# A change to a kernel

A Trainium2 kernel in raw Bass. Each change is traced through the code before it is run; then its result is given, and at the end why.

## The inputs

The reference program's inputs, by name, type and shape:

~~~text
x: float32 [6250, 128]
src: int32 [200000]
dst: int32 [200000]
edge_attr_32: float32 [200000, 32]
L0_gnn_W1: float32 [128, 128]
L0_gnn_b1: float32 [128]
L0_gnn_W2: float32 [128, 128]
L0_gnn_b2: float32 [128]
L1_gnn_W1: float32 [160, 128]
L1_gnn_b1: float32 [128]
L1_gnn_W2: float32 [256, 128]
L1_gnn_b2: float32 [128]
~~~

## The kernel

This version passes the check below. Parts that the changes do not touch are left out, as marked.

~~~python
from contextlib import ExitStack
import concourse.bass as bass
from concourse import mybir
F32 = mybir.dt.float32
BF16 = mybir.dt.bfloat16
F16 = mybir.dt.float16
I32 = mybir.dt.int32
ALU = mybir.AluOpType
ACT = mybir.ActivationFunctionType
AX = mybir.AxisListType
P = 128
N = 6250
E = 200000
D = 128
DE = 32
GB = 4
NG = 13
NB = GB * NG
NP = NB * P
GN = GB * P
TC = 4
CE = TC * P
SLOTS = 8
HALF = SLOTS // 2
NCH = 392
NT = NCH * TC
EP = NT * P
TURNS = NCH // SLOTS
CR = 98
CQ = NCH // CR
CT = CE * CQ // P
HT = 8
HSTEPS = NT // (2 * HT)
W = 8
STRIP = 256
SW = STRIP // W
STRIPS = 16
NW = STRIPS * SW
SEG = 8
SEGS = SW // SEG
BANKS = 4
UNIT = 6
ROW = 16
FIRST_VISITS = (59, 26, 20, 17, 15, 14, 13, 12, 11, 11, 10, 10, 10, 9, 9, 9, 9, 8, 8, 8, 8, 8, 7, 7, 7, 7, 7, 7, 7, 7, 7, 6)
RUNS = (((2, 6), (2, 5)), ((2, 5), (2, 4)), ((4, 4),), ((4, 4),)) + 7 * (((4, 3),),) + 4 * (((4, 2),),)
TURN_AFTER = {(0, 0): 0, (0, 2): 1} | {(s, SW // SEG - 1): s + 1 for s in range(1, STRIPS)}
SB = (N + P - 1) // P
KEYS = W * SB
VISITS = list(FIRST_VISITS) + [k for runs in RUNS for n, k in runs for _ in range(n * SEG)]
VB = (sum(VISITS) + P - 1) // P
EDGE_ROWS = EP // ROW + max(VISITS) * (P // ROW)
PARTS = 3
MASKED = -1048576.0
EXACT = 256.0
EPS = 1e-5
assert NP >= N + P and EP >= E and NCH % SLOTS == 0 and NT % (2 * HT) == 0
assert STRIPS % 2 == 0 and len(VISITS) == NW and KEYS <= 512 and SB == 12 * SEGS + 1 and STRIP % P == 0
assert SEG % BANKS == 0
assert max(k for runs in RUNS for _, k in runs) <= UNIT
def build(nc, t, out):
    with ExitStack() as ctx:
        def sb(name, shape, dt=F32):
            return ctx.enter_context(nc.sbuf_tensor(name, shape, dt))
        def ps(name, shape):
            return ctx.enter_context(nc.psum_tensor(name, shape, F32))
        def sem(name):
            return ctx.enter_context(nc.semaphore(name))
        tables = [nc.dram_tensor(f"table{k}", (NP, D), F32, kind="Internal").ap() for k in range(3)]
        tiles_dram = nc.dram_tensor("tiles", (2, NT), I32, kind="Internal").ap()
        starts_dram = nc.dram_tensor("starts_of_nodes", (NP, 1), I32, kind="Internal").ap()
        own_dram = nc.dram_tensor("own", (P, NP), F32, kind="Internal").ap()
        counts_dram = nc.dram_tensor("counts", (STRIPS, P, SB * STRIP), BF16, kind="Internal").ap()
        consts = sb("consts", [P, 3 * P + KEYS + VB + 2 * SB])
        ident, iota, key_iota = consts[:, 0:P], consts[:, P:2 * P], consts[:, 2 * P:2 * P + KEYS]
        above = consts[:, 2 * P + KEYS:3 * P + KEYS]
        visit_key = consts[:, 3 * P + KEYS:3 * P + KEYS + VB]
        node_half = consts[:, 3 * P + KEYS + VB:3 * P + KEYS + VB + SB]
        minus_node = consts[:, 3 * P + KEYS + VB + SB:]
        iota_bf = sb("iota_bf", [P, P], BF16)
        ones = sb("ones", [P, P])
        zero_strip = sb("zero_strip", [P, STRIP], BF16)
        conv_w = sb("conv_w", [P, 2, D])
        conv_b = sb("conv_b", [P, 2])
        msg_w = sb("msg_w", [P, D])
        msg_b = sb("msg_b", [P, D])
        edge_w = sb("edge_w", [P, TC, D])
        upd_w = sb("upd_w", [P, 2, D])
        upd_b = sb("upd_b", [P, D])
        agg = sb("agg", [P, NP])
        count = sb("count", [P, NB])
        degree = sb("degree", [P, NB])
        dinv = sb("dinv", [P, NB])
        atleast1 = sb("atleast1", [P, NB])
        inv_count = sb("inv_count", [P, NB])
        region_a = sb("region_a", [P, SB * STRIP])
        region_b = sb("region_b", [P, NB * PARTS * D // 2])
        used = [0]
        def carve(columns, dt=F32):
            a = used[0]
            used[0] += columns
            assert used[0] <= SB * STRIP
            return region_a[:, a:a + columns].bitcast(dt)
        dst_i = carve(NT, I32)
        part_i = carve(NT, I32)
        dst_lo = carve(NT // 2, BF16)
        dst_hi = carve(NT // 2, BF16)
        hot_lo = carve(HT * P, BF16).rearrange("p (s t n) -> p s t n", s=2, t=HT)
        hot_hi = carve(HT * NB, BF16).rearrange("p (s t n) -> p s t n", s=2, t=HT)
        tile_min = carve(NT, I32)
        tile_max = carve(NT, I32)
        rows_i = carve(CQ * CE, I32)
        part_columns = region_a[:, VB * 2 * P:VB * 3 * P].bitcast(I32)
        assert VB * 3 * P <= 3 * NT + (HT * (P + NB))
        split_edges = region_a[:, 0:VB * 2 * P].rearrange("p (v k e) -> p v k e", v=VB, k=2)
        used[0] = 0
        counts = [carve(SB * STRIP // 2, BF16).rearrange("p (h d) -> p h d", h=SB) for _ in range(2)]
        used[0] = 0
        h2 = carve(NP)
        msgs = carve(2 * TC * D).rearrange("p (s d) -> p s d", s=2)
        attr = carve(SLOTS * P).rearrange("p (s d) -> p s d", s=SLOTS)
        parts = region_b[:].bitcast(BF16).rearrange("p (h k d) -> p h k d", h=NB, k=PARTS)
        visit_edges = region_a[:, VB * 3 * P:VB * 5 * P].bitcast(I32).rearrange("p (v k e) -> p v k e", v=VB, k=2)
# ... lines 123 to 139 left out
        upto = sb("upto", [1, NCH])
        row_min = sb("row_min", [P, CQ * TC], I32)
        row_max = sb("row_max", [P, CQ * TC], I32)
        before_dense = sb("before_dense", [P, 2])
        turns_i = sb("turns_i", [P, 4], I32)
# ... lines 145 to 147 left out
        judged = sb("judged", [1, 4])
        flag = sb("flag", [1, 1], I32)
        idx = sb("idx", [P, 2, HALF * TC], I32)
        rows = sb("rows", [P, SLOTS, TC * D])
        onehot = sb("onehot", [P, 2, TC, P])
        onehot_x = sb("onehot_x", [P, TC, P])
        iota_x = sb("iota_x", [P, P])
        iota_key = sb("iota_key", [P, KEYS], F16)
        hot_src = sb("hot_src", [P, 2, UNIT, P], BF16)
        hot_key = sb("hot_key", [P, 2, UNIT, KEYS], BF16)
        zero_bf = sb("zero_bf", [P, P], BF16)
        stats = sb("stats", [P, GB, 6])
        moments = sb("moments", [P, GB, 2])
        std = sb("std", [P, GB])
        rstd = sb("rstd", [P, GB])
        eps = sb("eps", [P, 1])
        degree_root = sb("degree_root", [P, NB])
        normed = sb("normed", [P, GB, D])
        feat = sb("feat", [P, GN])
        feat_agg = sb("feat_agg", [P, GN])
        scaled = sb("scaled", [P, GN])
        tab = sb("tab", [P, GB, D])
        rest = [onehot_x[:], onehot[:, 1]]
        def upper(a):
            return a.bitcast(BF16)[:, :, 1::2]
        rows_flat = rows[:].rearrange("p s c -> p (s c)")
        searched_out, greatest = rows_flat[:, 0:NT], rows_flat[:, NT:2 * NT]
        diag = onehot[:, 0]
        ps_sum = [ps("ps_sum0", [P, 512]), ps("ps_sum1", [P, 512])]
        ps_extra = ps("ps_extra", [P, 512])
        ps_pre = [ps("ps_pre0", [P, 512]), ps("ps_pre1", [P, 512])]
        ps_turn = ps("ps_turn", [P, 512])
        ps_node = ps("ps_node", [P, 512])
        ps_feat = ps("ps_feat", [P, 512])
        count_banks = [ps_pre[0], ps_pre[1], ps_turn, ps_extra]
        loaded = sem("loaded")
        setup_ready = sem("setup_ready")
        edge_w_loaded = sem("edge_w_loaded")
        rows_loaded = sem("rows_loaded")
        first_x_loaded = sem("first_x_loaded")
        rows_reduced = sem("rows_reduced")
        tiles_stored = sem("tiles_stored")
        tiles_loaded = sem("tiles_loaded")
        count_copied = sem("count_copied")
        before_ready = sem("before_ready")
        starts_ready = sem("starts_ready")
        mixed_ready = sem("mixed_ready")
        turns_ready = sem("turns_ready")
        searched = sem("searched")
        tiles_found = sem("tiles_found")
        node_tiles_gathered = sem("node_tiles_gathered")
        ends_loaded = sem("ends_loaded")
        per_node_ready = sem("per_node_ready")
        per_node_turned = sem("per_node_turned")
        starts_turned = sem("starts_turned")
        starts_int = sem("starts_int")
        starts_stored = sem("starts_stored")
        starts_gathered = sem("starts_gathered")
        visit_rows_ready = sem("visit_rows_ready")
        visits_gathered = sem("visits_gathered")
        visits_split = sem("visits_split")
        visits_turned = sem("visits_turned")
        visits_copied = sem("visits_copied")
        tables_ready = sem("tables_ready")
        dve_did = sem("dve_did")
        held = {e: sem(f"held_{e}") for e in ("dve", "act", "pool", "sp")}
        parts_split = sem("parts_split")
# ... lines 215 to 220 left out
        G = {k: sem(f"node_{k}") for k in (
            "stats", "moments", "std", "normed", "turned", "diag", "row", "scaled", "shifted", "back", "x1",
            "feat", "products", "tab", "tab_stored", "tab_free", "own_turned", "own", "part", "rest", "h2", "freed")}
        rstd_ready = sem("rstd_ready")
        x_loaded = sem("x_loaded")
        own_stored = sem("own_stored")
        own_restored = [sem("own_restored_0"), sem("own_restored_1")]
        C = {k: sem(f"count_{k}") for k in ("hot", "built", "evacuated", "stored_a", "stored_b", "loaded_a", "loaded_b")}
# ... lines 229 to 234 left out
        dense_done = sem("dense_done")
        def gather_sems(name, every=True, apart=HALF):
            gathered = [sem(f"gathered_{s}_{name}") for s in range(SLOTS // apart)]
            return {"every": every, "apart": apart, "gathered": gathered} | {k: sem(f"{k}_{name}") for k in (
                "idx_a", "idx_b", "onehot", "summed", "added",
                "x_onehot", "x_summed", "x_added")}
        shared_passes = [gather_sems(f"shared_{n}", False, 2) for n in range(2)]
        full_passes = [gather_sems(f"full_{n}") for n in range(2)]
        msg_pass = gather_sems("msg", True, 1)
        attr_loaded = [sem("attr_loaded_a"), sem("attr_loaded_b")]
        pre_ready = sem("pre_ready")
        msgs_ready = sem("msgs_ready")
        fin = {k: sem(f"fin_{k}") for k in ("copied", "multiplied", "free", "out", "out_free", "stored", "steps")}
        block = ctx.enter_context(nc.Block())
        N_LOADS = 11
        LAST = NB // GB
        def group(n, g):
            return g + n * NG
        def groups_ahead(engine, step):
            with engine.Fori(0, NG - 1) as g:
                step(g, g + 1)
            step(NG - 1, None)
        def turn_at(first, i):
            return i if isinstance(first, int) else (first + i).with_bounds(min_val=0, max_val=TURNS - 1)
        SEARCHES = [range(q * SB // 4, (q + 1) * SB // 4) for q in range(4)]
        def mixed_of(engine):
            engine.wait_ge(mixed_ready, 1)
            return engine.value_load(mixed_i[0:1, 0:1], min_val=0, max_val=1)
        def units_of(k):
            return [min(UNIT, k - j) for j in range(0, k, UNIT)]
        def each_segment(segment, begins, ends):
            unit = 0
            for strip in range(STRIPS):
                begins(strip)
                for seg in range(SEGS):
                    windows = []
                    for w in range(strip * SW + seg * SEG, strip * SW + seg * SEG + SEG):
                        windows.append((w, unit, VISITS[w]))
                        unit += len(units_of(VISITS[w]))
                    segment(strip, seg, windows)
                ends(strip)
        def visits_upto(w):
            return sum(VISITS[:w])
        @block.sync
        def _(sp):
            sp.dma_start(rows_i[0:CR, :], t["dst_rows"].rearrange("r q e -> r (q e)")).then_inc(rows_loaded, 16)
            sp.dma_start(dst_i, t["dst_t"]).then_inc(loaded, 16)
            sp.dma_start(consts[:], t["consts"]).then_inc(loaded, 16)
            sp.dma_start(visit_plan[:], t["visit_plan"]).then_inc(loaded, 16)
            for n in range(2):
                sp.dma_start(conv_w[:, n], t[f"L0_gnn_W{n + 1}"]).then_inc(loaded, 16)
                sp.dma_start(conv_b[:, n:n + 1], t[f"L0_gnn_b{n + 1}"].rearrange("(p a) -> p a", a=1)).then_inc(loaded, 16)
            sp.dma_start(msg_w[:], t["L1_gnn_W1"][0:D, :]).then_inc(loaded, 16)
            sp.dma_start(msg_b[:], t["L1_gnn_b1"].rearrange("(a d) -> a d", a=1).to_broadcast([P, D])).then_inc(loaded, 16)
            sp.dma_start(upd_w[:], t["L1_gnn_W2"].rearrange("(k p) d -> p k d", k=2)).then_inc(loaded, 16)
            sp.dma_start(upd_b[:], t["L1_gnn_b2"].rearrange("(a d) -> a d", a=1).to_broadcast([P, D])).then_inc(loaded, 16)
            sp.wait_ge(rows_reduced, 1)
            sp.dma_start(tiles_dram[0].rearrange("(p q) -> p q", p=CR), row_min[0:CR, :]).then_inc(tiles_stored, 16)
            sp.dma_start(tiles_dram[1].rearrange("(p q) -> p q", p=CR), row_max[0:CR, :]).then_inc(tiles_stored, 16)
            sp.wait_ge(tiles_stored, 32)
            sp.dma_start(tile_min, tiles_dram[0:1, :].to_broadcast([P, NT])).then_inc(tiles_loaded, 16)
            sp.dma_start(tile_max, tiles_dram[1:2, :].to_broadcast([P, NT])).then_inc(tiles_loaded, 16)
            sp.dma_start(agg[:], t["x_nodes"].rearrange("p b d -> p (b d)")).then_inc(first_x_loaded, 16)
            sp.wait_ge(setup_ready, 1)
            for j in range(TC):
                sp.dma_start(edge_w[DE * j:DE * (j + 1), j, :], t["L1_gnn_W1"][D:D + DE, :]).then_inc(edge_w_loaded, 16)
            sp.wait_ge(starts_int, 1)
            sp.dma_start(starts_dram.rearrange("(b p) a -> b (p a)", p=P), starts_i[:]).then_inc(starts_stored, 16)
            mixed = mixed_of(sp)
            with sp.If(mixed < 1):
                sp.wait_ge(starts_stored, 16)
                sp.dma_start(ends_i[:], starts_dram[1:1 + SB * P].rearrange("(b p) a -> b (p a)", p=P)).then_inc(ends_loaded, 16)
            def store_table(n):
                table = tables[n].rearrange("(g b p) d -> g p b d", b=GB, p=P)
                if n == 0:
                    sp.sem_inc(G["tab_free"], 1)
                with sp.Fori(0, NG) as g:
                    sp.wait_ge(G["tab"], group(n, g) + 1)
                    sp.dma_start(table[bass.ds(g, 1)].rearrange("a p b d -> (a p) b d"), tab[:]).then_inc(G["tab_stored"], 16)
                    sp.wait_ge(G["tab_stored"], group(n, g) * 16 + 16)
                    sp.sem_inc(G["tab_free"], 1)
            def load_edges(e, first, turns, messages=False):
                def load_indices(at, h):
                    sp.dma_start(idx[:, h], t["src_t"][:, bass.ds(at * (SLOTS * TC) + h * HALF * TC, HALF * TC)]
                                 ).then_inc(e["idx_" + "ab"[h]], 16)
                for h in range(2):
                    load_indices(turn_at(first, 0), h)
                with sp.Fori(0, turns) as i:
                    for h in range(2):
                        if messages:
                            sp.wait_ge(e["added"], i * SLOTS + HALF * (h + 1))
                            sp.dma_start(attr[:, h * HALF:(h + 1) * HALF],
                                         t["attr_t"][:, bass.ds(turn_at(first, i) * SLOTS + h * HALF, HALF)]
                                         ).then_inc(attr_loaded[h], 16)
                    for h in range(2):
                        for s in range(h * HALF, (h + 1) * HALF, e["apart"]):
                            sp.wait_ge(e["gathered"][s // e["apart"]], (i + 1) * (16 * TC * e["apart"]))
                        load_indices(turn_at(first, i) + 1, h)
                for h in range(2):
                    sp.wait_ge(e["idx_" + "ab"[h]], turns * 16 + 16)
                    sp.sem_inc(held["sp"], 1)
            def shared(n):
                first = sp.value_load(turns_i[0:1, 0:1], min_val=0, max_val=TURNS - 1)
                turns = sp.value_load(turns_i[0:1, 1:2], min_val=1, max_val=TURNS)
                load_edges(shared_passes[n], first, turns)
            def full(n):
                sp.wait_ge(full_ready[n], 1)
                sp.dma_start(agg[:], own_dram).then_inc(own_restored[n], 16)
                load_edges(full_passes[n], 0, TURNS)
            for n in range(2):
                store_table(n)
                sp.wait_ge(G["own"], NG * (n + 1))
                sp.dma_start(own_dram, agg[:]).then_inc(own_stored, 16)
                if n == 0:
# ... lines 349 to 361 left out
            store_table(2)
            load_edges(msg_pass, 0, TURNS, True)
            rows_out = out.rearrange("(g b p) d -> g p b d", b=GB, p=P)
            sp.sem_inc(fin["out_free"], 1)
# ... lines 366 to 372 left out
        def _(pool):
            def gather(e, n, turns):
                with pool.Fori(0, turns) as i:
                    for h in range(2):
                        pool.wait_ge(e["idx_" + "ab"[h]], i * 16 + 16)
                        for k in range(HALF * TC):
                            s, j = h * HALF + k // TC, k % TC
                            if j == 0:
                                pool.wait_ge(e["added"], i * SLOTS + s + 1)
                                pool.sem_inc(held["pool"])
                            nc.gpsimd.indirect_dma_start(
                                rows[:, s, j * D:(j + 1) * D], None, tables[n],
                                bass.IndirectOffsetOnAxis(ap=idx[:, h, k:k + 1], axis=0),
                            ).then_inc(e["gathered"][s // e["apart"]], 16)
# ... lines 387 to 421 left out
        def _(pe):
            mm = nc.tensor.matmul
            pe.wait_ge(loaded, 16 * N_LOADS)
            pe.wait_ge(setup_ready, 1)
            mixed = mixed_of(pe)
            with pe.If(mixed > 0):
                mm(ps_node[:, 0:NB], zero_bf[:], zero_bf[:, 0:NB], start=True, stop=False, skip_group_check=True)
                pe.sem_inc(hist_used, 2)
                with pe.Fori(0, HSTEPS) as i:
                    for s in range(2):
                        pe.wait_ge(lo_ready, i * 2 + s + 1)
                        pe.wait_ge(hi_ready, i * 2 + s + 1)
                        for j in range(HT):
                            last = mm(ps_node[:, 0:NB], hot_lo[:, s, j], hot_hi[:, s, j], start=False, stop=False,
                                      skip_group_check=True)
                        last.then_inc(hist_used, 1)
                mm(ps_node[:, 0:NB], zero_bf[:], zero_bf[:, 0:NB], start=False, stop=True,
                   skip_group_check=True).then_inc(count_ready, 1)
                pe.wait_ge(count_copied, 1)
                mm(ps_turn[:, 0:NB], above, count[:], start=True, stop=True).then_inc(before_ready, 1)
                mm(ps_feat[:, 0:NB], ones[:], count[:], start=True, stop=True).then_inc(before_ready, 1)
            pe.wait_ge(starts_ready, 1)
            nc.tensor.transpose(ps_sum[0][0:NB, 0:P], starts[:, 0], ident).then_inc(starts_turned, 1)
            with pe.If(mixed < 1):
                pe.wait_ge(per_node_ready, 1)
                nc.tensor.transpose(ps_sum[1][:, 0:SB], per_node[:], ident[0:SB, 0:SB]).then_inc(per_node_turned, 1)
            def turn(to, of):
                for b in range(GB):
                    last = nc.tensor.transpose(to[:, b * P:(b + 1) * P], of(b), ident)
                return last
            def node_phase(n):
                def row(g):
                    pe.wait_ge(G["diag"], group(n, g) - NG + 1)
                    mm(ps_pre[1][:], ones[:], diag.rearrange("p b n -> p (b n)"), start=True, stop=True).then_inc(G["row"], 1)
                def back(g):
                    pe.wait_ge(G["shifted"], g + 1)
                    turn(ps_pre[0], lambda b: feat_agg[:, b * P:(b + 1) * P]).then_inc(G["back"], 1)
                def turned(g):
                    pe.wait_ge(G["normed"], g + 1 + NG * (n // 2))
                    turn(ps_turn, lambda b: normed[:, b]).then_inc(G["turned"], 1)
                def step(g, ahead):
                    k = group(n, g)
# ... lines 464 to 471 left out
                    for b in range(GB):
                        last = mm(ps_node[:, b * D:(b + 1) * D], feat[:, b * P:(b + 1) * P], w, start=True, stop=True)
                    last.then_inc(G["products"], 1)
                    if n == 1 and ahead is not None:
                        row(ahead)
# ... lines 477 to 483 left out
                if n == 2:
                    back(0)
                if n == 0:
                    turned(0)
                groups_ahead(pe, step)
            def sum_chunk(e, i, s, lhs):
                c = i * SLOTS + s
                if e["every"]:
                    more = pe.value_load(chunk_window[0:1, 1, bass.ds(c, 1)], min_val=0, max_val=NB)
                    with pe.If(more > 0):
                        a = pe.value_load(chunk_window[0:1, 2, bass.ds(c, 1)], min_val=0, max_val=NCH * NB)
                        with pe.Fori(0, more) as k:
                            pe.wait_ge(e["x_onehot"], a + k + 2)
                            pe.wait_ge(e["x_added"], a + k + 1)
                            for j in range(TC):
                                last = mm(ps_extra[:, 0:P], lhs[:, j * D:(j + 1) * D], onehot_x[:, j], start=(j == 0), stop=(j == TC - 1))
                            last.then_inc(e["x_summed"], 1)
                pe.wait_ge(e["added"], c + 7)
                pe.wait_ge(e["onehot"], c + 1)
                for j in range(TC):
                    last = mm(ps_sum[s % 2][:, 0:P], lhs[:, j * D:(j + 1) * D], onehot[:, s % 2, j], start=(j == 0), stop=(j == TC - 1))
                last.then_inc(e["summed"], 1)
            def edge_turn(e, i, messages=False, between=lambda s: None):
                def before(s):
                    if s % e["apart"] == 0:
                        pe.wait_ge(e["gathered"][s // e["apart"]], (i + 1) * (16 * TC * e["apart"]))
                    if messages:
                        if s % HALF == 0:
                            pe.wait_ge(attr_loaded[s // HALF], i * 16 + 16)
                        pe.wait_ge(msgs_ready, i * SLOTS + s + 1)
                        mm(ps_pre[s % 2][:], attr[:, s], edge_w[:].rearrange("p j d -> p (j d)"), start=True, stop=False)
                        mm(ps_pre[s % 2][:], ident, rows[:, s], start=False, stop=True).then_inc(pre_ready, 1)
                def after(s):
                    if messages:
                        pe.wait_ge(msgs_ready, i * SLOTS + s + 3)
                    sum_chunk(e, i, s, msgs[:, s % 2] if messages else rows[:, s])
                before(0)
                for s in range(1, SLOTS):
                    between(s - 1)
                    before(s)
                    after(s - 1)
                between(SLOTS - 1)
                after(SLOTS - 1)
            def build_window(w, unit, k):
                bank = count_banks[w % BANKS][:, 0:KEYS]
                pe.wait_ge(C["evacuated"], w + 1)
                for u, n in enumerate(units_of(k)):
                    pe.wait_ge(C["hot"], unit + u + 1)
                    for j in range(n):
                        ins = mm(bank, hot_src[:, (unit + u) % 2, j], hot_key[:, (unit + u) % 2, j], start=(u == 0 and j == 0),
                                 stop=(u * UNIT + j == k - 1), skip_group_check=True)
                    ins.then_inc(C["built"], 1)
            def strip_bank(buf):
                return (ps_feat if buf else ps_node)[:, 0:STRIP]
            def apply(buf, h):
                for k in range(PARTS):
                    ins = mm(strip_bank(buf), parts[:, h, k], counts[buf][:, h], start=(h == 0 and k == 0),
                             stop=(h == SB - 1 and k == PARTS - 1), skip_group_check=True)
                if h == SB - 1:
                    ins.then_inc(applied[buf], 1)
            def shared(n):
                e = shared_passes[n]
# ... lines 546 to 548 left out
                def turn_beside(i):
                    with pe.If(turns > i):
                        edge_turn(e, i)
                if n == 0:
                    pe.sem_inc(C["built"], 2)
                    def segment(strip, seg, windows):
                        other = 1 - strip % 2
                        for j, (w, unit, k) in enumerate(windows):
                            build_window(w, unit, k)
                            if strip:
                                for h in range(seg * 12 + j * 12 // SEG, seg * 12 + (j + 1) * 12 // SEG):
                                    apply(other, h)
                        if (strip, seg) in TURN_AFTER:
                            turn_beside(TURN_AFTER[strip, seg])
                    def strip_begins(strip):
                        if strip:
                            pe.wait_ge(C["evacuated"], strip * SW + BANKS)
                            pe.wait_ge(strip_added[1 - strip % 2], (strip + 1) // 2)
                    def strip_ends(strip):
                        if strip:
                            apply(1 - strip % 2, SB - 1)
# ... lines 570 to 575 left out
                    def pair(use):
                        for buf in range(2):
                            if not isinstance(use, int):
                                pe.wait_ge(C["loaded_" + "ab"[buf]], use * 16)
                            pe.wait_ge(strip_added[buf], use + (STRIPS // 2 + 1))
                            for h in range(SB):
                                apply(buf, h)
                        turn_beside(use)
# ... lines 584 to 591 left out
            def full(n):
                pe.sem_inc(full_passes[n]["summed"], 2)
                with pe.Fori(0, TURNS) as i:
                    edge_turn(full_passes[n], i)
            node_phase(0)
            pe.wait_ge(visits_split, 1)
            for b in range(VB):
                if b >= 2:
                    pe.wait_ge(visits_copied, b - 1)
                for k in range(2):
                    last = nc.tensor.transpose(ps_sum[b % 2][:, k * P:(k + 1) * P], split_edges[:, b, k], ident)
                last.then_inc(visits_turned, 1)
            pe.wait_ge(tables_ready, 1)
            shared(0)
            pe.wait_ge(most_ready, 1)
            mm(ps_turn[0:1, 0:P], found[:, 0:1], ident, start=True, stop=True).then_inc(most_turned, 1)
            mm(ps_extra[0:1, 0:1], found[:, 3:4], ones[:, 0:1], start=True, stop=True).then_inc(most_turned, 1)
            pe.wait_ge(flag_ready, 1)
            flagged = pe.value_load(flag[0:1, 0:1], min_val=0, max_val=1)
# ... lines 611 to 618 left out
            pe.sem_inc(msg_pass["summed"], 2)
            pe.wait_ge(edge_w_loaded, 16 * TC)
            with pe.Fori(0, TURNS) as i:
                edge_turn(msg_pass, i, True)
            pe.sem_inc(fin["multiplied"], 1)
            with pe.Fori(0, NG) as g:
                pe.wait_ge(fin["copied"], g * 2 + 2)
                pe.wait_ge(fin["free"], g + 1)
                for b in range(GB):
                    mm(ps_node[:, b * D:(b + 1) * D], feat[:, b * P:(b + 1) * P], upd_w[:, 0], start=True, stop=True)
                for b in range(GB):
                    last = mm(ps_feat[:, b * D:(b + 1) * D], feat_agg[:, b * P:(b + 1) * P], upd_w[:, 1], start=True, stop=True)
                last.then_inc(fin["multiplied"], 1)
        @block.scalar
        def _(act):
            def hold(s, value):
                act.wait_ge(s, value)
                act.sem_inc(held["act"], 1)
# ... lines 637 to 645 left out
            def node_phase(n):
                def std_of(g):
                    act.wait_ge(G["moments"], g + 1 + NG * (n // 2))
                    nc.scalar.activation(std[:], moments[:, :, 1], ACT.Sqrt, bias=eps[:]).then_inc(G["std"], 1)
                def shifted(g):
                    act.wait_ge(G["scaled"], NG + g + 1)
                    nc.scalar.activation(feat_agg[:], scaled[:], ACT.Identity, bias=conv_b[:, 1:2]).then_inc(G["shifted"], 1)
                def features(g):
                    if n == 1:
                        act.wait_ge(G["scaled"], g + 1)
                    else:
                        act.wait_ge(G["turned"], g + 1 + NG * (n // 2))
                    act.wait_ge(G["freed"], group(n, g) + 1)
                    if n == 1:
                        nc.scalar.activation(feat[:], scaled[:], ACT.Relu, bias=conv_b[:, 0:1]).then_inc(G["feat"], 1)
                    else:
                        nc.scalar.activation(feat[:], ps_turn[:], ACT.Relu).then_inc(G["feat"], 1)
                    if n == 2:
                        nc.scalar.activation(h2[:, bass.ds(g * GN, GN)], ps_turn[:], ACT.Relu).then_inc(G["h2"], 1)
                def step(g, ahead):
                    k = group(n, g)
# ... lines 667 to 677 left out
                    hold(G["own_turned"], k + 1)
                    nc.scalar.activation(agg[:, bass.ds(g * GN, GN)], ps_feat[:], ACT.Copy).then_inc(G["own"], 1)
                    for j in range(1, PARTS):
                        hold(G["rest"], k * 2 + j)
# ... lines 682 to 691 left out
            def segment(strip, seg, windows):
                for j, (w, unit, k) in enumerate(windows):
                    hold(C["built"], unit + len(units_of(k)) + 2)
                    at = seg * (SEG * W) + j * W
                    nc.scalar.activation(
                        counts[strip % 2][:, :, at:at + W],
                        count_banks[w % BANKS][:, 0:KEYS].rearrange("p (d h) -> p h d", h=SB), ACT.Copy,
                        accum_out=row_sums[:, w:w + 1]).then_inc(C["evacuated"], 1)
            def strip_begins(strip):
                if strip >= 2:
                    act.wait_ge(applied[strip % 2], strip // 2)
                    act.wait_ge(C["stored_" + "ab"[strip % 2]], strip // 2 * 16)
                    act.sem_inc(held["act"], 1)
            def strip_ends(strip):
                act.wait_ge(C["evacuated"], strip * SW + (SW + BANKS))
                act.dma_start(counts_dram[strip], counts[strip % 2].rearrange("p h d -> p (h d)")
                              ).then_inc(C["stored_" + "ab"[strip % 2]], 16)
            def shared(n):
                if n == 0:
                    act.sem_inc(C["evacuated"], BANKS)
                    each_segment(segment, strip_begins, strip_ends)
                else:
                    act.wait_ge(C["stored_a"], 8 * STRIPS)
                    act.wait_ge(C["stored_b"], 8 * STRIPS)
                    with act.Fori(1, STRIPS // 2) as use:
                        for buf in range(2):
                            strip = ((use - 1) * 2 + buf).with_bounds(min_val=0, max_val=STRIPS - 3 + buf)
                            act.wait_ge(applied[buf], use + STRIPS // 2)
                            act.dma_start(counts[buf].rearrange("p h d -> p (h d)"),
                                          counts_dram[bass.ds(strip, 1)].rearrange("a p c -> (a p) c")
                                          ).then_inc(C["loaded_" + "ab"[buf]], 16)
            node_phase(0)
            shared(0)
            act.wait_ge(flag_ready, 1)
            flagged = act.value_load(flag[0:1, 0:1], min_val=0, max_val=1)
            node_phase(1)
            with act.If(flagged < 1):
                shared(1)
            act.wait_ge(x_loaded, 16)
            node_phase(2)
            act.wait_ge(G["h2"], NG)
            e = msg_pass
            act.sem_inc(msgs_ready, 2)
            with act.Fori(0, TURNS) as i:
                for s in range(SLOTS):
                    act.wait_ge(pre_ready, i * SLOTS + s + 1)
                    act.wait_ge(e["summed"], i * SLOTS + s + 1)
                    nc.scalar.activation(msgs[:, s % 2], ps_pre[s % 2][:], ACT.Relu).then_inc(msgs_ready, 1)
            act.wait_ge(e["added"], SLOTS + NCH)
            with act.Fori(0, NG) as g:
                hold(fin["multiplied"], g + 1)
                nc.scalar.activation(feat[:], h2[:, bass.ds(g * GN, GN)], ACT.Copy).then_inc(fin["copied"], 1)
                nc.scalar.activation(feat_agg[:], agg[:, bass.ds(g * GN, GN)], ACT.Copy).then_inc(fin["copied"], 1)
        @block.vector
        def _(dve):
            v = nc.vector
            steps = [0]
            def link(ins):
                steps[0] += 1
                ins.then_inc(dve_did, 1)
                dve.wait_ge(dve_did, steps[0])
            def hold(s, value):
                dve.wait_ge(s, value)
                dve.sem_inc(held["dve"], 1)
            v.memset(edge_w[:], 0.0).then_inc(dve_did, 1)
            v.memset(row_sums[:], 0.0).then_inc(dve_did, 1)
            v.memset(ones[:], 1.0).then_inc(dve_did, 1)
            v.memset(zero_bf[:], 0.0).then_inc(dve_did, 1)
            v.memset(zero_strip[:], 0.0).then_inc(dve_did, 1)
            steps[0] = 5
            link(v.memset(eps[:], EPS))
            dve.sem_inc(setup_ready, 1)
            dve.wait_ge(rows_loaded, 16)
            row = rows_i[0:CR, :].rearrange("p (t e) -> p t e", e=P)
            v.tensor_reduce(row_min[0:CR, :], row, AX.X, ALU.min)
            link(v.tensor_reduce(row_max[0:CR, :], row, AX.X, ALU.max))
            dve.drain()
            dve.sem_inc(rows_reduced, 1)
            dve.wait_ge(loaded, 16 * N_LOADS)
            v.tensor_copy(iota_bf[:], iota)
            v.tensor_copy(iota_key[:], key_iota)
            dve.wait_ge(tiles_loaded, 32)
            v.tensor_copy(greatest, tile_max)
            link(v.tensor_tensor(searched_out[0:1, 0:NT - 1], tile_max[0:1, 0:NT - 1], tile_min[0:1, 1:NT], ALU.is_gt))
            link(v.tensor_reduce(mixed_f[:], searched_out[0:1, 0:NT - 1], AX.X, ALU.max))
            link(v.tensor_copy(mixed_i[:], mixed_f[:]))
            dve.sem_inc(mixed_ready, 1)
            dve.wait_ge(tiles_loaded, 32)
            by_chunk = [a.rearrange("p (c t) -> p c t", t=TC) for a in (tile_min, tile_max, dst_i, dst_rel[:])]
            chunk_min = part_i[:, 0:NCH]
            chunk_max = part_i[:, NCH:2 * NCH]
            link(v.tensor_reduce(chunk_min, by_chunk[0], AX.X, ALU.min))
            link(v.tensor_reduce(chunk_max, by_chunk[1], AX.X, ALU.max))
            link(v.tensor_tensor(by_chunk[3], by_chunk[2], chunk_min.unsqueeze(2).to_broadcast([P, NCH, TC]), ALU.subtract))
            before = part_i[:].bitcast(F32)
            link(v.tensor_copy(chunk_window[:, 0], chunk_min[0:1]))
            link(v.tensor_tensor(chunk_max[0:1], chunk_max[0:1], chunk_min[0:1], ALU.subtract))
            link(v.tensor_single_scalar(chunk_window[:, 1], chunk_max[0:1], 7, ALU.arith_shift_right))
            def counted_ahead(table, f):
                link(v.tensor_copy(f, table[:, 1]))
                link(v.tensor_tensor_scan(f, f, f, 0.0, ALU.add, ALU.bypass))
                link(v.tensor_tensor(table[:, 2], f, table[:, 1], ALU.subtract))
# ... lines 794 to 811 left out
            with dve.If(mixed > 0):
# ... lines 813 to 827 left out
                dve.wait_ge(count_ready, 1)
                v.tensor_copy(count[:], ps_node[:, 0:NB])
                dve.drain()
                dve.sem_inc(count_copied, 1)
# ... lines 832 to 837 left out
                dve.drain()
                v.tensor_tensor(starts[:, 0], starts[:, 2], ps_turn[:, 0:NB], ALU.add).then_inc(starts_ready, 1)
            with dve.Else():
                for q, blocks in enumerate(SEARCHES):
# ... lines 842 to 876 left out
            def block_of(a, g):
                return lambda b: a[:, bass.ds(g * GN + b * P, P)]
            def mean_and_variance(block_of, n, g):
                k = g + NG * (n // 2)
                for b in range(GB):
                    v.bn_stats(stats[:, b], block_of(b)).then_inc(G["stats"], 1)
                if not (isinstance(k, int) and k == 0):
                    hold(G["normed"], k)
                hold(G["stats"], k * GB + GB)
                for b in range(GB):
                    last = v.bn_aggr(moments[:, b], stats[:, b])
                last.then_inc(G["moments"], 1)
            def normalise(block_of, n, g):
                k = g + NG * (n // 2)
                dve.wait_ge(G["moments"], k + 1)
                dve.wait_ge(G["std"], k + 1)
                v.reciprocal(rstd[:], std[:]).then_inc(rstd_ready, 1)
                dve.wait_ge(rstd_ready, k + 1)
                for b in range(GB):
                    last = v.tensor_scalar(normed[:, b], block_of(b), moments[:, b, 0:1], rstd[:, b:b + 1],
                                           ALU.subtract, ALU.mult)
                last.then_inc(G["normed"], 1)
            def node_phase(n):
                def dinv_of(g):
                    return dinv[:, bass.ds(g * GB, GB)].unsqueeze(2)
                def diagonal(g):
                    v.tensor_tensor(diag, ident[:, None, :].to_broadcast([P, GB, P]), dinv_of(g).to_broadcast([P, GB, P]),
                                    ALU.mult).then_inc(G["diag"], 1)
                def scale(g):
                    dve.wait_ge(G["row"], group(n, g) - NG + 1)
                    v.tensor_tensor(scaled[:], agg[:, bass.ds(g * GN, GN)], ps_pre[1][:], ALU.mult).then_inc(G["scaled"], 1)
                def add_x(g):
                    cols = bass.ds(g * GN, GN)
                    dve.wait_ge(G["back"], g + 1)
                    v.tensor_tensor(region_b[:, cols], h2[:, cols], ps_pre[0][:], ALU.add).then_inc(G["x1"], 1)
                def rows_of(g):
                    k = group(n, g)
                    nodes = ps_node[:].rearrange("p (b d) -> p b d", b=GB)
                    dve.wait_ge(G["products"], k + 1)
                    dve.wait_ge(G["tab_free"], k + 1)
# ... lines 917 to 924 left out
                def step_0_or_1(g, ahead):
# ... lines 926 to 937 left out
                    for j in range(PARTS - 1):
                        whole = rest[0] if j else tab[:]
                        v.tensor_tensor(rest[j], whole, upper(whole), ALU.subtract).then_inc(G["rest"], 1)
                        dve.wait_ge(G["rest"], k * 2 + j + 1)
                    dve.wait_ge(G["own"], k + 1)
                    dve.wait_ge(G["part"], k * PARTS + PARTS)
                def step_2(g, ahead):
                    if ahead is not None:
                        diagonal(ahead)
                    hold(G["x1"], g + 1)
                    mean_and_variance(block_of(region_b, g), n, g)
                    if ahead is not None:
                        scale(ahead)
                    normalise(block_of(region_b, g), n, g)
                    if ahead is not None:
                        add_x(ahead)
                    rows_of(g)
# ... lines 955 to 965 left out
            def edge_turn(e, i, first):
# ... lines 967 to 971 left out
                def hot(s):
                    at = turn_at(first, i) * SLOTS + s
                    if e["every"]:
                        bases[s] = dve.value_load(chunk_window[0:1, 0, bass.ds(at, 1)], min_val=0, max_val=NP - P)
                    v.tensor_tensor(onehot[:, s % 2], iota[:, None, :].to_broadcast([P, TC, P]),
                                    dst_rel[:, bass.ds(at * TC, TC)].unsqueeze(2).to_broadcast([P, TC, P]),
                                    ALU.is_equal).then_inc(e["onehot"], 1)
                def add(s):
                    c = i * SLOTS + s
                    at = turn_at(first, i) * SLOTS + s
                    if e["every"]:
                        more = dve.value_load(chunk_window[0:1, 1, bass.ds(at, 1)], min_val=0, max_val=NB)
                        with dve.If(more > 0):
# ... lines 985 to 987 left out
                            with dve.Fori(0, more) as k:
                                v.tensor_scalar(iota_x[:], iota_x[:], float(P), None, ALU.add)
                                dve.drain()
                                v.tensor_tensor(onehot_x[:], iota_x[:, None, :].to_broadcast([P, TC, P]),
                                                dst_rel[:, bass.ds(at * TC, TC)].unsqueeze(2).to_broadcast([P, TC, P]),
                                                ALU.is_equal).then_inc(e["x_onehot"], 1)
                                dve.wait_ge(e["x_summed"], a + k + 1)
# ... lines 995 to 1006 left out
            def start_pass(e):
                dve.sem_inc(e["added"], SLOTS)
                dve.sem_inc(e["x_added"], 1)
                dve.sem_inc(e["x_onehot"], 1)
            def one_hots(windows):
                for w, unit, k in windows:
                    at = visits_upto(w)
                    for u, n in enumerate(units_of(k)):
                        hold(C["built"], unit + u + 1)
                        for j in range(n):
                            v.tensor_scalar(hot_src[:, (unit + u) % 2, j], iota_bf[:], visit[:, at, 0:1], None, ALU.is_equal)
                            ins = v.tensor_scalar(hot_key[:, (unit + u) % 2, j], iota_key[:], visit[:, at, 1:2], None, ALU.is_equal)
                            at += 1
                        ins.then_inc(C["hot"], 1)
            def add_strip(strip, buf, uses):
                dve.wait_ge(applied[buf], uses)
                cols = bass.ds(strip * STRIP, STRIP)
                bank = ps_feat if buf else ps_node
                v.tensor_tensor(agg[:, cols], agg[:, cols], bank[:, 0:STRIP], ALU.add).then_inc(strip_added[buf], 1)
                dve.drain()
# ... lines 1027 to 1032 left out
                def turn_beside(i):
                    with dve.If(turns > i):
                        edge_turn(e, i, first)
                        dve.drain()
# ... lines 1037 to 1039 left out
                    def segment(strip, seg, windows):
                        one_hots(windows)
                        if (strip, seg) in TURN_AFTER:
                            turn_beside(TURN_AFTER[strip, seg])
                    def strip_ends(strip):
                        if strip:
                            add_strip(strip - 1, 1 - strip % 2, (strip + 1) // 2)
# ... lines 1047 to 1049 left out
                    def pair(use, strip):
                        for buf in range(2):
                            add_strip(strip + buf, buf, use + (STRIPS // 2 + 1))
                        turn_beside(use)
# ... lines 1054 to 1062 left out
            def full(n):
                e = full_passes[n]
                start_pass(e)
                unmask(rows_flat[:, 0:NT])
                dve.wait_ge(own_stored, 16 * (n + 1))
                dve.sem_inc(full_ready[n], 1)
                dve.wait_ge(own_restored[n], 16)
                with dve.Fori(0, TURNS) as i:
                    edge_turn(e, i, 0)
                dve.drain()
            def unmask(shift):
                v.tensor_scalar(shift, dst_rel[:], MASKED / 2, -MASKED, ALU.is_lt, ALU.mult)
                dve.drain()
                v.tensor_tensor(dst_rel[:], dst_rel[:], shift, ALU.add)
                dve.drain()
            def verdict():
# ... lines 1079 to 1083 left out
                dve.wait_ge(most_turned, 2)
                link(v.tensor_reduce(judged[:, 0:1], ps_turn[0:1, 0:P], AX.X, ALU.max))
                link(v.tensor_scalar(judged[:, 0:1], judged[:, 0:1], EXACT, None, ALU.is_gt))
                link(v.tensor_scalar(judged[:, 1:2], ps_extra[0:1, 0:1], 0.0, None, ALU.not_equal))
# ... lines 1088 to 1104 left out
            for b in range(VB):
                dve.wait_ge(visits_turned, b + 1)
                last = v.tensor_copy(visit[:, b * P:(b + 1) * P].rearrange("p v k -> p k v"),
                                     ps_sum[b % 2][:, 0:2 * P].rearrange("p (k v) -> p k v", k=2))
                last.then_inc(visits_copied, 1)
            dve.wait_ge(visits_copied, VB)
            dve.sem_inc(tables_ready, 1)
# ... lines 1112 to 1130 left out
            dve.sem_inc(fin["free"], 1)
            nodes = ps_node[:].rearrange("p (b d) -> p b d", b=GB)
            sums = ps_feat[:].rearrange("p (b d) -> p b d", b=GB)
            with dve.Fori(0, NG) as g:
                dve.wait_ge(fin["multiplied"], g + 2)
                v.tensor_tensor(tab[:], sums, inv_count[:, bass.ds(g * GB, GB)].unsqueeze(2).to_broadcast([P, GB, D]),
                                ALU.mult).then_inc(fin["steps"], 1)
                dve.wait_ge(fin["steps"], g * 3 + 1)
                v.tensor_tensor(tab[:], nodes, tab[:], ALU.add).then_inc(fin["steps"], 1)
                dve.wait_ge(fin["steps"], g * 3 + 2)
                dve.sem_inc(fin["free"], 1)
                v.tensor_tensor(tab[:], tab[:], upd_b[:, None, :].to_broadcast([P, GB, D]), ALU.add).then_inc(fin["steps"], 1)
                dve.wait_ge(fin["steps"], g * 3 + 3)
                dve.wait_ge(fin["out_free"], g + 1)
                v.scalar_tensor_tensor(out=normed[:], in0=tab[:], scalar=0.0, in1=x1[:, bass.ds(g * GB, GB)],
                                       op0=ALU.max, op1=ALU.add).then_inc(fin["out"], 1)
                dve.wait_ge(fin["out"], g + 1)
def kernel(**inputs):
    import numpy as np
    import concourse.bacc as bacc
    from concourse.bass_utils import run_bass_kernel_spmd
    nc = bacc.Bacc("TRN2", target_bir_lowering=False, num_devices=1)
    x = np.zeros((NP, D), np.float32)
    x[:N] = inputs["x"]
# ... lines 1155 to 1157 left out
    dst[:E] = inputs["dst"]
    attr = np.zeros((EP, DE), np.float32)
    attr[:E] = inputs["edge_attr_32"]
    long_src = np.concatenate([src, np.zeros(EDGE_ROWS * ROW + P - EP, np.int32)])
    long_dst = np.concatenate([dst, np.full(EDGE_ROWS * ROW + P - EP, N, np.int32)])
# ... lines 1163 to 1169 left out
    constants = np.concatenate([np.eye(P), np.tile(np.arange(P), (P, 1)), np.tile(np.arange(KEYS), (P, 1)),
                                np.triu(np.ones((P, P)), 1), visit_of[:, 2], node_half, -node_half], 1).astype(np.float32)
    arrays = {
# ... lines 1173 to 1175 left out
        "dst_rows": dst.reshape(CR, CQ, CE),
        "attr_t": attr.reshape(NCH, TC, P, DE).transpose(1, 3, 0, 2).reshape(P, NCH, P),
        "consts": constants,
        "visit_plan": visit_of[:, :2],
        "edge_rows": np.concatenate([long_src[at], long_dst[at]], 1),
    }
    for name in ("L0_gnn_W1", "L0_gnn_b1", "L0_gnn_W2", "L0_gnn_b2", "L1_gnn_W1", "L1_gnn_b1", "L1_gnn_W2", "L1_gnn_b2"):
        arrays[name] = inputs[name]
    arrays = {f"{k}_in": np.ascontiguousarray(a) for k, a in arrays.items()}
    t = {k[:-3]: nc.dram_tensor(k, a.shape, mybir.dt.from_np(a.dtype), kind="ExternalInput").ap() for k, a in arrays.items()}
    out = nc.dram_tensor("out_nodes", (NP, D), F32, kind="ExternalOutput").ap()
# ... lines 1187 to 1190 left out
~~~

## The check

Each version is built for the chip and then run in the instruction-level simulator with its race detector on. The run must end, and the outputs must be finite and agree with the reference within bounds. A version can fail by a data race, a semaphore race, a deadlock, NaN or inf, wrong values, a read of memory that it has not written, or a refusal by the build. The simulator fills memory that was never written with NaN and refuses most reads of bytes that still belong to an earlier tile.

## Change 1, to the kernel above

~~~diff
--- before.py
+++ after.py
@@ -83,7 +83,7 @@
         conv_b = sb("conv_b", [P, 2])
         msg_w = sb("msg_w", [P, D])
         msg_b = sb("msg_b", [P, D])
-        edge_w = sb("edge_w", [P, TC, D])
+        edge_w = sb("edge_w", [P, 2, D])
         upd_w = sb("upd_w", [P, 2, D])
         upd_b = sb("upd_b", [P, D])
         agg = sb("agg", [P, NP])
@@ -175,9 +175,11 @@
         diag = onehot[:, 0]
         ps_sum = [ps("ps_sum0", [P, 512]), ps("ps_sum1", [P, 512])]
         ps_extra = ps("ps_extra", [P, 512])
-        ps_pre = [ps("ps_pre0", [P, 512]), ps("ps_pre1", [P, 512])]
-        ps_turn = ps("ps_turn", [P, 512])
-        ps_node = ps("ps_node", [P, 512])
+        ps_quad = ps("ps_quad", [P, 4 * 512])
+        pre_halves = ps_quad[:].rearrange("p (s h c) -> p s h c", s=2, h=2)[:, :, :, 0:2 * D]
+        ps_pre = [ps_quad[:, 0:512], ps_quad[:, 512:1024]]
+        ps_turn = ps_quad[:, 1024:1536]
+        ps_node = ps_quad[:, 1536:2048]
         ps_feat = ps("ps_feat", [P, 512])
         count_banks = [ps_pre[0], ps_pre[1], ps_turn, ps_extra]
         loaded = sem("loaded")
@@ -297,7 +299,7 @@
             sp.dma_start(agg[:], t["x_nodes"].rearrange("p b d -> p (b d)")).then_inc(first_x_loaded, 16)
             sp.wait_ge(setup_ready, 1)
             for j in range(TC):
-                sp.dma_start(edge_w[DE * j:DE * (j + 1), j, :], t["L1_gnn_W1"][D:D + DE, :]).then_inc(edge_w_loaded, 16)
+                sp.dma_start(edge_w[DE * j:DE * (j + 1), j % 2, :], t["L1_gnn_W1"][D:D + DE, :]).then_inc(edge_w_loaded, 16)
             sp.wait_ge(starts_int, 1)
             sp.dma_start(starts_dram.rearrange("(b p) a -> b (p a)", p=P), starts_i[:]).then_inc(starts_stored, 16)
             mixed = mixed_of(sp)
@@ -511,8 +513,13 @@
                         if s % HALF == 0:
                             pe.wait_ge(attr_loaded[s // HALF], i * 16 + 16)
                         pe.wait_ge(msgs_ready, i * SLOTS + s + 1)
-                        mm(ps_pre[s % 2][:], attr[:, s], edge_w[:].rearrange("p j d -> p (j d)"), start=True, stop=False)
-                        mm(ps_pre[s % 2][:], ident, rows[:, s], start=False, stop=True).then_inc(pre_ready, 1)
+                        for h in range(2):
+                            half = slice(h * P // 2, (h + 1) * P // 2)
+                            mm(pre_halves[:, s % 2, h], attr[half, s], edge_w[half].rearrange("p j d -> p (j d)"),
+                               start=True, stop=False, tile_position=(h * P // 2, 0))
+                        for h in range(2):
+                            last = mm(pre_halves[:, s % 2, h], ident, rows[:, s, h * 2 * D:(h + 1) * 2 * D], start=False, stop=True)
+                        last.then_inc(pre_ready, 1)
                 def after(s):
                     if messages:
                         pe.wait_ge(msgs_ready, i * SLOTS + s + 3)
@@ -736,7 +743,8 @@
                 for s in range(SLOTS):
                     act.wait_ge(pre_ready, i * SLOTS + s + 1)
                     act.wait_ge(e["summed"], i * SLOTS + s + 1)
-                    nc.scalar.activation(msgs[:, s % 2], ps_pre[s % 2][:], ACT.Relu).then_inc(msgs_ready, 1)
+                    nc.scalar.activation(msgs[:, s % 2].rearrange("p (h c) -> p h c", h=2), pre_halves[:, s % 2], ACT.Relu
+                                         ).then_inc(msgs_ready, 1)
             act.wait_ge(e["added"], SLOTS + NCH)
             with act.Fori(0, NG) as g:
                 hold(fin["multiplied"], g + 1)
~~~

### Trace

1. The diff, hunk by hunk.
   - `edge_w` shrinks from `[P, TC, D]` to `[P, 2, D]`.
   - Four one-bank PSUM tensors become views. `ps_quad` is `[P, 2048]` F32, `ps_pre` is its columns 0-511 and 512-1023, `ps_turn` is 1024-1535 and `ps_node` is 1536-2047. `pre_halves` is a `[P, 2, 2, 256]` view.
   - The `edge_w` DMAs go to column block `j % 2`.
   - In `before(s)` two matmuls become four: two with K=64 and `tile_position=(h * 64, 0)`, two through `ident`. `pre_ready` still gets one increment.
   - The message `activation` reads `pre_halves[:, s % 2]` in one instruction.

2. PSUM space. The tensors are `ps_sum0`, `ps_sum1`, `ps_extra`, `ps_quad` (2048 * 4 = 8192 bytes, four banks) and `ps_feat`. That is 1 + 1 + 1 + 4 + 1 = 8 banks, or 16 KiB per partition. It fits exactly, as 2 + 1 + 2 + 1 + 1 + 1 = 8 did before. Every preceding tensor is a whole bank, so the views start on bank edges.

3. Uses under the old names. `ps_pre[1][:]`, `ps_turn[0:1, 0:P]`, `ps_node[:].rearrange(...)` and `count_banks[w % BANKS][:, 0:KEYS]` now index access patterns instead of handles. Sub-slicing or rearranging such views already occurs, for example `diag.rearrange` and `ident[0:SB, 0:SB]`. Each view keeps 512 columns, so every printed slice stays inside its own bank.

4. `edge_w` contents. `v.memset(edge_w[:], 0.0)` covers all `[P, 2, D]`. `link` waits for six increments of `dve_did` before `setup_ready`, for which SP waits. The DMAs write:
   - j=0: partitions 0-31, block 0
   - j=1: partitions 32-63, block 1
   - j=2: partitions 64-95, block 0
   - j=3: partitions 96-127, block 1

   They are disjoint, and PE waits `edge_w_loaded` for 16 * 4 = 64. The final value needs all four DMAs, so no partial count can satisfy it.

5. Are the products the same? `attr_t` is transposed to `(TC, DE, NCH, P)`, so partition 32j + e holds feature e of tile j. For h=0, `half` is 0:64. `edge_w[half]` flattened has tile 0's weights in rows 0-31, columns 0-127, and tile 1's in rows 32-63, columns 128-255, with zeros elsewhere. The product gives columns 0-255 of the old result. For h=1, `half` is 64:128, which gives tiles 2 and 3, the old columns 256-511. The `ident` matmul adds `rows[:, s, h*256:(h+1)*256]`, the matching columns. The blocks dropped from the old matmul multiplied only zeros.

6. Matmul operands. `lhsT` is `[64, 128]`, `rhs` is `[64, 256]` and the output is `[128, 256]`, within one bank. The Trainium skill's TensorE page asks that the tile position match the start partitions: operands start at 0 and 64, output at partition 0, and the positions are (0, 0) and (64, 0). The legal starts 0/32/64/96 include both.

7. Do two row tiles meet in one bank? The view orders columns as (s, h, c) with c=512 cut to 256. Slot parity 0 gives bank 0 for h=0 and bank 1 for h=1; parity 1 gives banks 2 and 3. The two K=64 matmuls, which may run concurrently, write different banks. The PSUM page's warning about different row tiles in one bank × quadrant therefore has nothing to bite on there. The next write into bank 0 is the full-height `ident` matmul, which needs row groups 0-1, the ones the h=0 matmul used. It is not the disjoint row tile of that warning, and the page says matmuls start and complete in program order.

8. Accumulation. Each half's `start=True` clears the bits of its own bank only; no second start reaches that bank before the `ident` matmul. Had both halves stayed in one bank, the second start would have cleared the first's bits. Here the columns that were set are exactly those that are added to, and `stop=True` closes each group. The two open groups lie in separate banks.

9. Handover to ScalarE. `last.then_inc(pre_ready, 1)` is on h=1's `ident` matmul. Completion in program order covers the three before it. Is the increment count still one per chunk? Yes: chunk c waits for c + 1 on ScalarE.

10. Reuse of banks in the turn loop. `msgs_ready` starts at 2 and PE waits `i * SLOTS + s + 1`.
    - c=0 needs 1 and c=1 needs 2: both are met by the start increment.
    - c=2 needs 3, so activation 0 has finished reading banks 0 and 1.
    - c=200 needs 201: activations 0 to 198 are done, and 198 is the previous user of that parity.
    - c=391 needs 392, hence activation 389.

    While PE writes chunk c, ScalarE may read chunk c-1, which is in the other pair of banks. No collision.

11. The ScalarE instruction. The output is `msgs[:, s % 2]`, 512 columns viewed as `[P, 2, 256]`; the input is `[P, 2, 256]` with a step of 512. The element counts and order agree. The advanced-details page permits one instruction to read several PSUM banks. Columns 256-511 of a bank, which may hold old data, are not read.

12. New occupants: banks 2 and 3 (`ps_turn`, `ps_node`) were not written by the message pass before. Who last reads `ps_turn`? In `node_phase(2)` it is ScalarE, with `feat` and then `h2`. `act.wait_ge(G["h2"], NG)` precedes `act.sem_inc(msgs_ready, 2)`, and PE waits `msgs_ready` before its first message matmul. Being strict FIFO with `h2` after `feat`, both reads are finished.

13. Who last reads `ps_node`? VectorE in `rows_of(12)`. Chunk 1 is the first to write bank 3, and PE has waited `gathered` for chunks 0 and 1 by then. The gathers read table 2; SP stores it after `G["tab"]` reaches the group's count. The remainder of `rows_of` and the pool's wait between store and gather are left out, so the printed lines do not show the whole chain. Yet the gathered data depend on that read of `ps_node`, so an ordering of the table covers the bank too. `ps_pre` was guarded by the same start already.

14. After the pass, `fin` writes `ps_node`. PE waits `fin["copied"]` for 2, and ScalarE issues those copies after its last message activation, and after `added` reached `SLOTS + NCH`. Chunk 391's read of banks 2 and 3 precedes that. `ps_extra` and `ps_sum`, used by `sum_chunk`, lie outside `ps_quad`.

15. Earlier phases keep one bank per name, so count building in `count_banks` and `strip_bank` sees the same separation as before.

16. Weighing. No fault was found in values, banks, counts or space. The riskiest new access is the message matmul into `ps_node`'s bank at chunk 1, closed by the `gathered` wait through the table store, partly over unseen lines. For `ps_turn` the closing line is `act.wait_ge(G["h2"], NG)`. A smaller doubt is the builder's treatment of an F32 K=64 matmul with `tile_position`, where the position itself is legal. The forecast is that the version passes.

Verdict before the run: it passes the check (chance of passing: 87 in 100).

### Result

The version passed the check. It also gave the right result on a Trainium2 chip.

## Why change 1 passed

A near version failed with a data race:

~~~text
PsumBankConflict: PSUM bank conflict (core 0): PE WRITE(ps_quad) and the earlier Activation READ(ps_quad) both use PSUM bank 3, partitions 0-31, and nothing orders them: the earlier instruction is Activation instruction #788 and engine PE is only synchronized with Activation instructions through #787.
Prior Instruction I-12636 : ACT Activation wait:S[summed_msg]>=R[Activation_tmp_12632] out=[dt.float32@region_a_set+6656:[[12544, 128], [1, 512]]] in=[dt.float32@ps_quad_set:[[2048, 128], [512, 4], [1, 128]], 0, 1, 0] func=ActivationFunctionType.Relu  update:S[msgs_ready]++1
[cut]
~~~

From that version to this one (the hunks that bear on the fault; 3 others are left out):

~~~diff
--- before.py
+++ after.py
@@ -176,6 +176,6 @@
         ps_sum = [ps("ps_sum0", [P, 512]), ps("ps_sum1", [P, 512])]
         ps_extra = ps("ps_extra", [P, 512])
-        ps_quad = ps("ps_quad", [P, TC * 512])
-        quad = ps_quad[:].rearrange("p (j s d) -> p j s d", j=TC, d=D)
+        ps_quad = ps("ps_quad", [P, 4 * 512])
+        pre_halves = ps_quad[:].rearrange("p (s h c) -> p s h c", s=2, h=2)[:, :, :, 0:2 * D]
         ps_pre = [ps_quad[:, 0:512], ps_quad[:, 512:1024]]
         ps_turn = ps_quad[:, 1024:1536]
@@ -514,9 +514,10 @@
                             pe.wait_ge(attr_loaded[s // HALF], i * 16 + 16)
                         pe.wait_ge(msgs_ready, i * SLOTS + s + 1)
-                        for j in range(TC):
-                            own = slice(DE * j, DE * (j + 1))
-                            mm(quad[:, j, s % 2], attr[own, s], edge_w[own, :], start=True, stop=False, tile_position=(DE * j, 0))
-                        for j in range(TC):
-                            last = mm(quad[:, j, s % 2], ident, rows[:, s, j * D:(j + 1) * D], start=False, stop=True)
+                        for h in range(2):
+                            half = slice(h * P // 2, (h + 1) * P // 2)
+                            mm(pre_halves[:, s % 2, h], attr[half, s], edge_w[half].rearrange("p j d -> p (j d)"),
+                               start=True, stop=False, tile_position=(h * P // 2, 0))
+                        for h in range(2):
+                            last = mm(pre_halves[:, s % 2, h], ident, rows[:, s, h * 2 * D:(h + 1) * 2 * D], start=False, stop=True)
                         last.then_inc(pre_ready, 1)
                 def after(s):
@@ -743,5 +744,5 @@
                     act.wait_ge(pre_ready, i * SLOTS + s + 1)
                     act.wait_ge(e["summed"], i * SLOTS + s + 1)
-                    nc.scalar.activation(msgs[:, s % 2].rearrange("p (j d) -> p j d", j=TC), quad[:, :, s % 2], ACT.Relu
+                    nc.scalar.activation(msgs[:, s % 2].rearrange("p (h c) -> p h c", h=2), pre_halves[:, s % 2], ACT.Relu
                                          ).then_inc(msgs_ready, 1)
             act.wait_ge(e["added"], SLOTS + NCH)
~~~

The easiest place to break is the overlap of PE and ScalarE. `msgs_ready` starts at 2, and `pe.wait_ge(msgs_ready, i * SLOTS + s + 1)` proves only that the activation two chunks back is done, so ScalarE may still read chunk c-1 while PE writes chunk c.

The line that keeps this right is `rearrange("p (s h c) -> p s h c", s=2, h=2)`. It makes the parity `s` the outer index: even chunks use banks 0 and 1 of `ps_quad`, odd chunks its banks 2 and 3.

The near version had `"p (j s d) -> p j s d"`. There `quad[:, :, s % 2]` touched all four banks for either parity and changed only the columns. The message shows this: the read is `[[2048, 128], [512, 4], [1, 128]]` from offset 0, and PE is synchronized only through #787, so nothing orders its write after #788, which reads the message's bank 3. That number need not be the fourth bank of `ps_quad`: three one-bank tensors are declared before it, so if banks are given out in that order, bank 3 of PSUM is the first bank of `ps_quad`. The PE write is cut from the message; likely it belongs to the next chunk.

The deciding rule is in the PSUM page and the message agrees: two engines may not use one bank × quadrant at once, even at disjoint columns.

Within a chunk, h=0 and h=1 also get different banks, so the two row tiles do not meet in one bank.

The trace in hindsight. The forecast was right. Step 10 decided it: chunk 200 needs 201, which is the 2 of the start plus activations 0 to 198; chunk 391 needs 392, hence activation 389. Its sentence that ScalarE may read chunk c-1 during PE's writes is the overlap in the near version's message. Step 7 closed the row-tile risk.



Step 13 rested on left-out lines (the rest of `rows_of`, the pool's wait), as it said. The result settles the doubt about the builder accepting an F32 K=64 matmul with `tile_position`, and the right result on the chip covers that run there.

To carry over. When double-buffered matmul outputs are spread over several PSUM banks, work out the bank of each slot from the view's index order, and compare it with how far the semaphore lets PE run ahead of the reader; disjoint columns of one bank do not separate two engines.
